# A change to a kernel

A Trainium2 kernel in Tile. Each change is traced through the code before it is run; then its result is given, and at the end why.

## The inputs

The reference program's inputs, by name, type and shape:

~~~text
x: float32 [1, 512, 512]
ctx_1024: float32 [1, 8192, 512]
itok_BxS_0_4095: int32 [1, 512]
itok_BxS2_1_4095: int32 [1, 8192]
L0_xattn_W_q: float32 [512, 512]
L0_xattn_b_q: float32 [512]
L0_xattn_W_kv: float32 [512, 1024]
L0_xattn_b_kv: float32 [1024]
L0_xattn_W_o: float32 [512, 512]
L0_xattn_b_o: float32 [512]
L0_attn_w_qkv: float32 [512, 1536]
L0_attn_w_o: float32 [512, 512]
L0_attn_log_scale: float32 [16]
L0_ffn_router_w: float32 [32, 512]
L0_ffn_router_bias: float32 [32]
L0_ffn_gate_w: float32 [32, 128, 512]
L0_ffn_up_w: float32 [32, 128, 512]
L0_ffn_down_w: float32 [32, 512, 128]
L0_ffn_sgate_w: float32 [512, 512]
L0_ffn_sup_w: float32 [512, 512]
L0_ffn_sdown_w: float32 [512, 512]
~~~

## The kernel

This version passes the check below. Parts that the changes do not touch are left out, as marked.

~~~python
import numpy as np
import concourse.bass as bass
import concourse.bacc as _bacc
import concourse.tile as tile
from concourse import mybir
from concourse.bass_utils import run_bass_kernel_spmd
F32 = mybir.dt.float32
F32R = mybir.dt.float32r
F16 = mybir.dt.float16
I32 = mybir.dt.int32
U32 = mybir.dt.uint32
AF = mybir.ActivationFunctionType
# ... lines 13 to 23 left out
E = 32
# ... lines 25 to 47 left out
NFLOAT = 8
NSLOT = E + NFLOAT
# ... lines 50 to 95 left out
        self.pool, self.bufs = pool, bufs
    def tile(self, shape, dtype, **kw):
        kw.setdefault("bufs", self.bufs)
        return self.pool.tile(shape, dtype, **kw)
class Kernel:
# ... lines 101 to 103 left out
    def pool(self, name, bufs=1, side="left", space=None):
# ... lines 105 to 132 left out
    def ln_stats(self, xs, pool):
# ... lines 134 to 145 left out
        for _ in range(4):
# ... lines 147 to 150 left out
    def lnT_chunk(self, c, xh, xl, x, pool, psum, tag, stats=None):
# ... lines 152 to 155 left out
        ps = psum.tile([128, 4, 128], F32, tag=tag, name="lnT")
        for kc in range(4):
            nc.tensor.transpose(ps[:, kc, :], xn[:, kc * 128:(kc + 1) * 128], self.ident)
# ... lines 159 to 167 left out
    def kpiece(self, c, kab, x, pool, w, bias, n=BT):
        hi, lo = c
        ps = pool.tile([128, 512], F32, tag="proj", name="kps")
        self.mm3(ps[:, :n], [(w[0][:, kc, x * 128:x * 128 + 128], w[1][:, kc, x * 128:x * 128 + 128],
                              hi[:, kc, :], lo[:, kc, :]) for kc in range(4)])
        self.nc.scalar.activation(kab[:, x // 2, x % 2, :], ps[:, :n], AF.Identity, bias=bias[:, x:x + 1])
    def krot(self, kab, cs, out, n=BT):
        for _ in self.krot_steps(kab, cs, out, n):
            pass
    def krot_steps(self, kab, cs, out, n=BT):
# ... lines 178 to 183 left out
        yield
        nc.vector.tensor_tensor(t2[:], kab[:], sin, ALU.mult)
        yield
        nc.vector.tensor_tensor(t1[:, :, 0, :], t1[:, :, 0, :], t2[:, :, 1, :], ALU.subtract)
        nc.vector.tensor_tensor(t1[:, :, 1, :], t1[:, :, 1, :], t2[:, :, 0, :], ALU.add)
        yield
# ... lines 190 to 208 left out
    def vpiece(self, c, cc, half, st):
# ... lines 210 to 212 left out
        ps, t = st[cc], slice(cc * 128, cc * 128 + 128)
        self.mm3(ps[:], [(hi[:, kc, t], lo[:, kc, t], self.wv[0][:, kc, :], self.wv[1][:, kc, :])
                         for kc in ((0, 1), (2, 3))[half]], start=half == 0, stop=half == 1)
        if half == 1:
            v = self.vpool.tile([128, 512], F32, tag="v", name="v", bufs=8)
            self.nc.scalar.copy(v[:], ps[:])
            st.setdefault("v", []).append(v)
# ... lines 220 to 265 left out
    def xattn(self):
# ... lines 267 to 276 left out
        with self.pool("pro") as pro, self.pool("prop", 4, space=PSUM) as prop:
            pos = pro.tile([128, 1280], I32, tag="s4", name="pos")
            nc.gpsimd.dma_start(pos[:, 0:768], t["ypos"][0:1, 0:768].to_broadcast([128, 768]))
            nc.gpsimd.dma_start(pos[:, 768:1280], t["xpos"].to_broadcast([128, 512]))
            x = []
            def load_x(c):
                x.append(pro.tile([128, 512], F32, tag="s0", name="x", bufs=4))
# ... lines 284 to 298 left out
            nc.vector.tensor_scalar(ang[:], pos[:], self.cst[:, C_FREQ:C_FREQ + 1], None, ALU.mult)
# ... lines 300 to 327 left out
            nc.sync.dma_start(qst[97:98, :, :], t["rows"][0:1, :].rearrange("o (h q) -> o h q", q=512))
            for k in ksts:
                nc.sync.dma_start(k[96:98, :, :], t["rows"][2:4, 0:4096].rearrange("o (h q) -> o h q", q=BT))
# ... lines 331 to 349 left out
        with self.pool("loop") as lp:
# ... lines 351 to 377 left out
            for b in range(nb):
# ... lines 379 to 395 left out
                for u in range(8):
# ... lines 397 to 424 left out
                    if has:
# ... lines 426 to 433 left out
                        if u >= 3:
                            next(steps, None)
# ... lines 436 to 477 left out
    def load_qkv(self, lo_eng=None, hi_eng=None):
        nc = self.nc
        self.wqkv = tuple(self.aw.tile([128, 4, 1536], F32R, name="wqkv" + s) for s in "hl")
        for kc in range(4):
            for s in range(3):
                raw = self.ow.tile([128, 1, 512], F32, tag="st", name="wqkv_raw", bufs=2)
                nc.sync.dma_start(raw[:, 0, :], self.t["wqkv"][:, kc, s * 512:s * 512 + 512])
                d = slice(s * 512, s * 512 + 512)
                self.split(self.wqkv[0][:, kc, d], self.wqkv[1][:, kc, d], raw[:, 0, :], lo_eng, hi_eng)
    def tables(self, pool):
        nc, t = self.nc, self.t
        pos = pool.tile([128, 1024], I32, tag="s3", name="cpos")
        for g in range(8):
            nc.gpsimd.dma_start(pos[16 * g:16 * g + 16, :], t["ypos"][g:g + 1, :].to_broadcast([16, 1024]))
        ang = pool.tile([128, 1024], F32, tag="s4", name="cang")
        nc.vector.tensor_scalar(ang[:], pos[:], self.cst[:, C_FREQ:C_FREQ + 1], None, ALU.mult)
# ... lines 494 to 512 left out
        ps = psum.tile([128, 512], F32, tag=tag, name="o")
# ... lines 514 to 520 left out
    def attn(self, gen):
# ... lines 522 to 526 left out
        at = atc.__enter__()
# ... lines 528 to 543 left out
        nc.sync.dma_start(qst[97:98, :, :], t["rows"][0:1, :].rearrange("o (h q) -> o h q", q=512))
        nc.sync.dma_start(kst[96:98, :, :], t["rows"][2:4, :].rearrange("o (h q) -> o h q", q=512))
# ... lines 546 to 549 left out
        with self.pool("atps", 2, space=PSUM) as psp:
# ... lines 551 to 554 left out
            for g in range(2):
# ... lines 556 to 558 left out
                for half in range(2):
                    tk = slice(half * 256, half * 256 + 256)
                    for w in range(2):
                        for ab in range(2):
                            o = w * 512 + (g * 2 + ab) * 128
                            self.mm3(ps[w][:, ab, tk], [(wh[:, kc, o:o + 128], wl[:, kc, o:o + 128],
                                                         xh[:, kc, tk], xl[:, kc, tk]) for kc in range(4)])
# ... lines 566 to 580 left out
            for c in range(4):
                ps = psp.tile([128, 512], F32, tag="o", name="v2ps")
                q = slice(c * 128, c * 128 + 128)
                self.mm3(ps[:], [(xh[:, kc, q], xl[:, kc, q], wh[:, kc, 1024:1536], wl[:, kc, 1024:1536])
                                 for kc in range(4)])
# ... lines 586 to 676 left out
    def xattn_general(self):
        tc, nc, t = self.tc, self.nc, self.t
        with (self.pool("gatt") as gp, self.pool("genp", 2, space=PSUM) as pp):
# ... lines 680 to 684 left out
            nc.sync.dma_start(kst[96:98, :, :], t["rows"][2:4, 0:4096].rearrange("o (h q) -> o h q", q=BT))
# ... lines 686 to 748 left out
            self.open_o("wo")
            self.load_qkv()
            self.OT = self.norm_split(pvo, pls, self.ow, pp, "proj", self.bv, None)
    def exp_exact(self, out, x, pool):
        nc = self.nc
        shp = list(x.shape)
        k = pool.tile(shp, F32, name="ex_k")
        r = pool.tile(shp, F32, name="ex_r")
        nc.vector.tensor_scalar(k[:], x[:], float(np.float32(1 / np.log(2.0))), MAGIC, ALU.mult, ALU.add)
        nc.vector.tensor_scalar(k[:], k[:], MAGIC, None, ALU.subtract)
        nc.vector.scalar_tensor_tensor(r[:], k[:], -LN2_HI, x[:], ALU.mult, ALU.add)
        nc.vector.scalar_tensor_tensor(r[:], k[:], -LN2_LO, r[:], ALU.mult, ALU.add)
        co = [1 / 5040, 1 / 720, 1 / 120, 1 / 24, 1 / 6, 0.5, 1.0]
        nc.vector.tensor_scalar(out[:], r[:], 1 / 40320, co[0], ALU.mult, ALU.add)
        for c in co[1:] + [1.0]:
            nc.vector.tensor_tensor(out[:], out[:], r[:], ALU.mult)
            nc.vector.tensor_scalar(out[:], out[:], c, None, ALU.add)
        nc.vector.tensor_scalar(k[:], k[:], 127.0, 8388608.0, ALU.add, ALU.mult)
        ki = pool.tile(shp, I32, name="ex_ki")
        nc.vector.tensor_copy(ki[:], k[:])
        nc.vector.tensor_tensor(out[:], out[:], ki[:].bitcast(F32), ALU.mult)
    def open_ring(self):
        self.rgc = self.pool("ring", side="right")
        self.rg = self.rgc.__enter__()
        self.ring = {}
        self.wq_next = 0
        for _ in range(RING):
            self.next_weights()
    def next_weights(self):
        i = self.wq_next
        if i >= len(ORDER):
            return
        self.wq_next += 1
        first = i % (RING + RING2) < RING
        w = (self.rg if first else self.rg2).tile([128, 3, 512], F32, tag="ew", name="ew",
                                                  bufs=RING if first else RING2)
        kind, e = ORDER[i]
        if kind == "f":
            self.nc.gpsimd.indirect_dma_start(
                w[:].rearrange("p i n -> p (i n)"), None, self.t["we"].rearrange("e p i n -> (e p) (i n)"),
                bass.IndirectOffsetOnAxis(ap=self.fidx[:, e:e + 1], axis=0))
        else:
            self.nc.sync.dma_start(w[:], self.t["we" if kind == "e" else "ws"][e])
        self.ring[kind, e] = w
    def moe(self):
        tc, nc, t = self.tc, self.nc, self.t
        x = self.x
        od = self.dpool.tile([NSLOT * 128, 512], F32, name="od")
        xd = self.dpool.tile([512, 512], F32, name="xd")
        IO = bass.IndirectOffsetOnAxis
        with self.pool("mo") as mo, self.pool("mop", 2, space=PSUM) as mp:
            rw = mo.tile([128, 4, 32], F32, name="rw")
            nc.sync.dma_start(rw[:], t["rw"])
            rb = mo.tile([128, 32], F32, name="rb")
            nc.sync.dma_start(rb[:], t["rb"].to_broadcast([128, 32]))
            rt = mo.tile([128, R_END], F16, name="rt")
            nc.sync.dma_start(rt[:], t["route"])
            xt = mo.tile([128, 4, 512], F32, name="xt3")
            lg = mo.tile([128, 4, 32], F32, name="lg")
            for c in range(4):
                q = slice(c * 128, c * 128 + 128)
                self.oproj_chunk(c, self.OT, self.wo, x[:, c, :], x[:, c, :], mp, "a")
                xn = mo.tile([128, 512], F32, tag="xn", name="xn3", bufs=2)
                mean, rstd = self.ln_stats([x[:, c, :]], mo)[0]
                nc.vector.tensor_scalar(xn[:], x[:, c, :], mean, rstd, ALU.subtract, ALU.mult)
                nc.sync.dma_start(xd[q, :], xn[:])
                ps = mp.tile([128, 4, 128], F32, tag="b", name="lnT3")
                for kc in range(4):
                    nc.tensor.transpose(ps[:, kc, :], xn[:, kc * 128:(kc + 1) * 128], self.ident)
                nc.scalar.copy(xt[:, :, q], ps[:])
                ps = mp.tile([128, 512], F32, tag="c", name="rps")
                for kc in range(4):
                    nc.tensor.matmul(ps[:, :32], xt[:, kc, q], rw[:, kc, :], start=kc == 0, stop=kc == 3)
                nc.vector.tensor_tensor(lg[:, c, :], ps[:, :32], rb[:], ALU.add)
            self.owc.__exit__(None, None, None)
            if "x2" in self.dbg:
                nc.sync.dma_start(self.dbg["x2"], x[:])
            rg2c = self.pool("ring2", side="right")
            self.rg2 = rg2c.__enter__()
            for _ in range(RING2):
# ... lines 829 to 842 stand in the diff
                nc.vector.tensor_tensor(h[:], h[:], gu[1][:], ALU.mult)
                return h
            def shared_down(k, h):
                w = self.ring["s", k]
                for c in range(4):
                    ps = mp.tile([128, 512], F32, tag="b", name="sd")
                    nc.tensor.matmul(ps[:], h[:, c * 128:c * 128 + 128], w[:, 2, :], start=True, stop=True)
                    nc.vector.tensor_tensor(x[:, c, :], x[:, c, :], ps[:], ALU.add)
                self.next_weights()
            B3 = [128, 4, 32]
            bc = lambda v: v.unsqueeze(2).to_broadcast(B3)
            sm = mo.tile([128, 3, 4], F32, name="sm")
            m8 = mo.tile([128, 4, 8], F32, name="m8")
            i8 = mo.tile([128, 4, 8], U32, name="i8")
            f8 = mo.tile([128, 4, 8], F32, name="f8")
            nc.vector.tensor_reduce(sm[:, 0, :], lg[:], AX.X, ALU.max)
            nc.vector.tensor_tensor(lg[:], lg[:], bc(sm[:, 0, :]), ALU.subtract)
            nc.scalar.activation(lg[:], lg[:], AF.Exp)
            nc.vector.tensor_reduce(sm[:, 1, :], lg[:], AX.X, ALU.add)
            nc.vector.reciprocal(sm[:, 1, :], sm[:, 1, :])
            nc.vector.tensor_tensor(lg[:], lg[:], bc(sm[:, 1, :]), ALU.mult)
            for c in range(4):
                nc.vector.max(m8[:, c, :], lg[:, c, :])
                nc.vector.max_index(i8[:, c, :], m8[:, c, :], lg[:, c, :])
            nc.vector.tensor_copy(f8[:], i8[:])
            oh = mo.tile([128, 4, 4, 32], F32, name="oh")
            iota = self.cst[:, C_IOTA:C_IOTA + 32]
            B4 = [128, 4, 4, 32]
            nc.vector.tensor_tensor(oh[:], iota.unsqueeze(1).unsqueeze(1).to_broadcast(B4),
                                    f8[:, :, 0:4].unsqueeze(3).to_broadcast(B4), ALU.is_equal)
            M = mo.tile([128, 4, 32], F32, name="M")
# ... lines 874 to 881 stand in the diff
            for c in range(4):
                for cc in range(c + 1):
                    nc.tensor.matmul(pos[:, c * 32:c * 32 + 32], lt if cc == c else ones, M16[:, cc, :],
                                     start=cc == 0, stop=cc == c)
            for c in range(4):
                nc.tensor.matmul(cnt, ones, M16[:, c, :], start=c == 0, stop=c == 3)
            posv = pos[:, 0:128].rearrange("p (c e) -> p c e", e=32)
            P1 = mo.tile([128, 4, 32], F32, name="P1")
            nc.vector.scalar_tensor_tensor(P1[:], posv, 1.0, M[:], ALU.add, ALU.mult)
            tok = self.cst[:, C_TOK:C_TOK + 4]
            slots = rt[:, R_SLOT:R_SLOT + 128]
            ixp = mp.tile([128, 512], F32, tag="c", name="ixp")
            idx = mo.tile([128, NSLOT], I32, name="idx")
            def onehot(s):
                o = mo.tile([128, 4, 128], F16, tag="o1", name="o1", bufs=4)
                for c in range(4):
                    src = P1[:, c, s:s + 1] if s < E else self.fl[:, c, s - E:s - E + 1]
                    nc.vector.tensor_scalar(o[:, c, :], slots, src, tok[:, c:c + 1], ALU.is_equal, ALU.mult)
                nc.vector.tensor_tensor(o[:, 0:2, :], o[:, 0:2, :], o[:, 2:4, :], ALU.add)
                nc.vector.tensor_tensor(o[:, 0, :], o[:, 0, :], o[:, 1, :], ALU.add)
                oht[s] = o
            def dispatch(i, n=1):
                for s in range(i, i + n):
                    nc.tensor.matmul(ixp[:, s:s + 1], oht[s][:, 0, :], ones[:, 0:1], start=True, stop=True)
                nc.vector.tensor_copy(idx[:, i:i + n], ixp[:, i:i + n])
                for s in range(i, i + n):
                    xg[s] = mo.tile([128, 512], F32, tag="xg", name="xg", bufs=4)
                    nc.gpsimd.indirect_dma_start(xg[s][:], None, xd[:], IO(ap=idx[:, s:s + 1], axis=0))
            def floats():
                pad = mo.tile([128, 2, 48], F32, name="pad")
# ... lines 912 to 969 stand in the diff
                ps = mp.tile([128, 4, 128], F32, tag="a", name="xTp")
                for kc in range(4):
                    nc.tensor.transpose(ps[:, kc, :], xg[i][:, kc * 128:kc * 128 + 128], self.ident)
                xT[i] = mo.tile([128, 4, 128], F32, tag="xT", name="xT", bufs=3)
                nc.scalar.copy(xT[i][:], ps[:])
            def wts(i):
                return self.ring[("e", i) if i < E else ("f", i - E)]
            def gateup(i):
                w = wts(i)
                ps = mp.tile([128, 2, 128], F32, tag="b", name="gu")
                for kc in range(4):
                    nc.tensor.matmul(ps[:], xT[i][:, kc, :], w[:, 0:2, kc * 128:kc * 128 + 128],
                                     start=kc == 0, stop=kc == 3)
                hh[i] = mo.tile([128, 128], F32, tag="hh", name="hh", bufs=2)
                nc.scalar.activation(hh[i][:], ps[:, 0, :], AF.Silu)
                nc.vector.tensor_tensor(hh[i][:], hh[i][:], ps[:, 1, :], ALU.mult)
            def htr(i):
                ps = mp.tile([128, 512], F32, tag="c", name="hTp")
                nc.tensor.transpose(ps[:, 0:128], hh[i][:], self.ident)
                hT[i] = mo.tile([128, 128], F32, tag="hT", name="hT", bufs=2)
                nc.vector.tensor_copy(hT[i][:], ps[:, 0:128])
            def down(i):
                ps = mp.tile([128, 512], F32, tag="d", name="dn")
                nc.tensor.matmul(ps[:], hT[i][:], wts(i)[:, 2, :], start=True, stop=True)
                o = mo.tile([128, 512], F32, tag="ot", name="ot", bufs=3)
# ... lines 995 to 1009 stand in the diff
            for i in range(NSLOT):
                gateup(i)
                if i + 2 < NSLOT:
# ... lines 1013 to 1035 stand in the diff
        self.rgc.__exit__(None, None, None)
        self.xpc.__exit__(None, None, None)
    def ffn(self):
        tc, nc, t = self.tc, self.nc, self.t
        x = self.x
        with (self.pool("ff") as ff, self.pool("ffw", 2) as fw,
              self.pool("ffp", 2, space=PSUM) as fp):
            xh = ff.tile([128, 4, 512], F32R, name="xh3")
            xl = ff.tile([128, 4, 512], F32R, name="xl3")
            self.oln(self.OT, self.wo, x, xh, xl, ff, fp)
            self.owc.__exit__(None, None, None)
            if "x2" in self.dbg:
                nc.sync.dma_start(self.dbg["x2"], x[:])
            rw = ff.tile([128, 4, 32], F32, name="rw")
            nc.sync.dma_start(rw[:], t["rw"])
            rb = ff.tile([128, 32], F32, name="rb")
            nc.sync.dma_start(rb[:], t["rb"].to_broadcast([128, 32]))
            xt = ff.tile([128, 4, 512], F32, name="xt3")
            nc.vector.tensor_tensor(xt[:], xh[:].bitcast(F32), xl[:].bitcast(F32), ALU.add)
            W = ff.tile([128, 4, 32], F32, name="W")
            wd = self.dpool.tile([32, 512], F32, tag="wd", name="wd")
            wt = ff.tile([32, 512], F32, name="wt")
            for c in range(4):
                q = slice(c * 128, c * 128 + 128)
                ps = fp.tile([128, 512], F32, tag="tr", name="rps")
                for kc in range(4):
                    nc.tensor.matmul(ps[:, :32], xt[:, kc, q], rw[:, kc, :], start=kc == 0, stop=kc == 3)
                lg = ff.tile([128, 32], F32, tag="lg", name="lg", bufs=2)
                nc.vector.tensor_tensor(lg[:], ps[:, :32], rb[:], ALU.add)
                m8 = ff.tile([128, 8], F32, tag="m8", name="m8", bufs=2)
                i8 = ff.tile([128, 8], U32, tag="i8", name="i8", bufs=2)
                f8 = ff.tile([128, 8], F32, tag="f8", name="f8", bufs=2)
                sm = ff.tile([128, 4], F32, tag="sm", name="sm", bufs=2)
                nc.vector.tensor_reduce(sm[:, 0:1], lg[:], AX.X, ALU.max)
                nc.vector.tensor_scalar(sm[:, 0:1], sm[:, 0:1], -1.0, None, ALU.mult)
                ex = ff.tile([128, 32], F32, tag="ex", name="ex", bufs=2)
                nc.scalar.activation(ex[:], lg[:], AF.Exp, bias=sm[:, 0:1], accum_out=sm[:, 1:2])
                nc.vector.reciprocal(sm[:, 1:2], sm[:, 1:2])
                nc.vector.tensor_scalar(ex[:], ex[:], sm[:, 1:2], None, ALU.mult)
                nc.vector.max(m8[:], ex[:])
                nc.vector.max_index(i8[:], m8[:], ex[:])
                nc.vector.tensor_copy(f8[:], i8[:])
                nc.vector.tensor_reduce(sm[:, 2:3], m8[:, 0:4], AX.X, ALU.add)
                nc.vector.tensor_scalar(sm[:, 2:3], sm[:, 2:3], 1e-12, None, ALU.max)
                nc.vector.reciprocal(sm[:, 2:3], sm[:, 2:3])
                nc.vector.tensor_scalar(m8[:, 0:4], m8[:, 0:4], sm[:, 2:3], None, ALU.mult)
                iota = self.cst[:, C_IOTA:C_IOTA + 32]
                tmp = ff.tile([128, 32], F32, tag="tmp", name="tmp", bufs=2)
                for k in range(4):
                    dst = W[:, c, :] if k == 0 else tmp[:]
                    nc.vector.tensor_scalar(dst, iota, f8[:, k:k + 1], m8[:, k:k + 1], ALU.is_equal, ALU.mult)
                    if k:
                        nc.vector.tensor_tensor(W[:, c, :], W[:, c, :], tmp[:], ALU.add)
                ps = fp.tile([128, 512], F32, tag="tr", name="wtps")
                nc.tensor.transpose(ps[0:32, 0:128], W[:, c, :], self.ident)
                nc.scalar.copy(wt[:, q], ps[0:32, 0:128])
            nc.sync.dma_start(wd[:], wt[:])
            foc = self.pool("ffo", space=PSUM)
            fo = foc.__enter__()
            outs = [fo.tile([128, 512], F32, name=f"fo{c}") for c in range(4)]
            for e in range(-4, E):
                first, last = e == -4, e == E - 1
                wgt = fw.tile([128, 3, 512], F32, tag="ew", name="ew")
                nc.sync.dma_start(wgt[:], t["we"][e] if e >= 0 else t["ws"][e + 4])
                wh = fw.tile([128, 3, 512], F32R, tag="ewh", name="ewh")
                wl = fw.tile([128, 3, 512], F32R, tag="ewl", name="ewl")
                for i in range(3):
                    self.split(wh[:, i, :], wl[:, i, :], wgt[:, i, :])
                gu = []
                for i in range(2):
                    ps = fp.tile([128, 512], F32, tag="tr" if i else "o", name="gu")
                    self.mm3(ps[:], [(wh[:, i, kc * 128:kc * 128 + 128], wl[:, i, kc * 128:kc * 128 + 128],
                                      xh[:, kc, :], xl[:, kc, :]) for kc in range(4)])
                    gu.append(ps)
                sg = fw.tile([128, 512], F32, tag="sg", name="sg")
                nc.scalar.activation(sg[:], gu[0][:], AF.Silu)
                hh = fw.tile([128, 512], F32, tag="hh", name="hh")
                nc.vector.tensor_tensor(hh[:], gu[1][:], sg[:], ALU.mult)
                if e >= 0:
                    wb = fw.tile([128, 512], F32, tag="wb", name="wb")
# ... lines 1116 to 1136 left out
def layout(x, ctx_1024, itok_BxS_0_4095, itok_BxS2_1_4095, L0_xattn_W_q, L0_xattn_b_q, L0_xattn_W_kv,
# ... lines 1138 to 1144 left out
    sg, su, sd = (a(v).reshape(-1, 512) for v in (L0_ffn_sgate_w, L0_ffn_sup_w, L0_ffn_sdown_w))
# ... lines 1146 to 1148 left out
    ws = np.stack([ex(sg.reshape(4, 128, 512)), ex(su.reshape(4, 128, 512)), sd.T.reshape(4, 128, 512)], 2)
    return {
        "cst": _consts(), "cst2": _consts2(), "rows": _rows(), "mask": _mask(), "route": _route(),
# ... lines 1152 to 1176 left out
~~~

## The check

Each version is built for the chip and then run in the instruction-level simulator with its race detector on. The run must end, and the outputs must be finite and agree with the reference within bounds. A version can fail by a data race, a semaphore race, a deadlock, NaN or inf, wrong values, a read of memory that it has not written, or a refusal by the build. The simulator fills memory that was never written with NaN and refuses most reads of bytes that still belong to an earlier tile. Tile gives a tile its slot at its first write; tiles of one tag take their slots in the order in which the code first writes them, while other ready work may be reordered; a deadlock over slots is found when the kernel is built. The race detector takes semaphore waits and drains, with what follows from them, as order. Queue order serves between TensorE's matmuls and transposes, except in the row-tile case below; on another engine it does not order a compute instruction's write after an earlier compute instruction's read, whatever the distance. It also counts as data races, when nothing orders them, two engines on one PSUM bank and 32-partition quadrant, reads included; two matmuls from different row tiles of one tiling mode into one bank and quadrant; and two Pool instructions in which different Q7 cores both read or both write the same 16 partitions, the cores being counted from each operand's start partition. A wait on an engine's compute instruction covers its earlier compute instructions. Most reads of SBUF or PSUM bytes last written under another tensor's name are refused, padding included.

## Change 1, to the kernel above

~~~diff
--- before.py
+++ after.py
@@ -829,14 +829,13 @@
                 self.next_weights()
             order = tc.manual_schedule()
             order.__enter__()
-            def shared_up(k):
+            def shared_up(k, i):
                 w = self.ring["s", k]
-                gu = [mp.tile([128, 512], F32, tag="a", name="sg"), mp.tile([128, 512], F32, tag="a", name="su")]
-                for i in range(2):
-                    for kc in range(4):
-                        nc.tensor.matmul(gu[i][:], w[:, i, kc * 128:kc * 128 + 128], xt[:, kc, :],
-                                         start=kc == 0, stop=kc == 3)
-                return gu
+                ps = mp.tile([128, 512], F32, tag="a", name="sgu")
+                for kc in range(4):
+                    nc.tensor.matmul(ps[:], w[:, i, kc * 128:kc * 128 + 128], xt[:, kc, :],
+                                     start=kc == 0, stop=kc == 3)
+                return ps
             def shared_h(gu):
                 h = mo.tile([128, 512], F32, tag="sh", name="sh", bufs=2)
                 nc.scalar.activation(h[:], gu[0][:], AF.Silu)
@@ -874,8 +873,7 @@
             nc.vector.tensor_reduce(M[:], oh[:].rearrange("p c k e -> p c e k"), AX.X, ALU.add)
             M16 = mo.tile([128, 4, 32], F16, name="M16")
             nc.vector.tensor_copy(M16[:], M[:])
-            gu = shared_up(0)
-            h0 = shared_h(gu)
+            gu0 = [shared_up(0, 0)]
             pos = mp.tile([128, 512], F32, tag="c", name="pos")
             cnt = pos[:, 128:160]
             ones, lt = rt[:, R_ONE:R_ONE + 128], rt[:, R_LT:R_LT + 128]
@@ -912,58 +910,86 @@
                 nc.gpsimd.memset(pad[:], 0.0)
                 X = mo.tile([128, 4, 32], F32, name="X")
                 xx, base, ba = X[:, 0, :], X[:, 1, :], X[:, 2, :]
+                yield
                 nc.vector.tensor_scalar(xx, cnt, 128.5, None, ALU.is_gt)
                 for v in (256.5, 384.5):
                     nc.vector.scalar_tensor_tensor(xx, cnt, v, xx, ALU.is_gt, ALU.add)
+                yield
                 nc.vector.tensor_copy(pad[:, 0, 16:48], xx)
                 a = 0
                 for sh in (1, 2, 4, 8, 16):
                     nc.vector.tensor_tensor(pad[:, 1 - a, 16:48], pad[:, a, 16:48], pad[:, a, 16 - sh:48 - sh], ALU.add)
                     a = 1 - a
                 incl = pad[:, a, 16:48]
+                yield
                 nc.vector.tensor_scalar(self.good[:, 2:3], incl[:, 31:32], NFLOAT + 0.5, None, ALU.is_lt)
+                yield
                 nc.vector.tensor_tensor(base, incl, xx, ALU.subtract)
+                yield
                 nc.vector.scalar_tensor_tensor(ba, base, 128.0, self.cst[:, C_ALT:C_ALT + 32], ALU.mult, ALU.add)
                 slot = mo.tile([128, 4, 32], F32, name="slot")
+                yield
                 nc.vector.scalar_tensor_tensor(slot[:], posv, 127.5, ba.unsqueeze(1).to_broadcast(B3),
                                                ALU.is_gt, ALU.mult)
+                yield
                 nc.vector.tensor_tensor(slot[:], slot[:], posv, ALU.add)
                 e128 = X[:, 3, :]
+                yield
                 nc.vector.tensor_scalar(e128, iota, 128.0, None, ALU.mult)
+                yield
                 nc.vector.tensor_tensor(slot[:], slot[:], e128.unsqueeze(1).to_broadcast(B3), ALU.add)
                 EF = mo.tile([128, NFLOAT, 32], F32, name="EF")
                 E2 = mo.tile([128, NFLOAT, 32], F32, name="E2")
                 F3 = [128, NFLOAT, 32]
                 fn = iota[:, 0:NFLOAT].unsqueeze(2).to_broadcast(F3)
+                yield
                 nc.vector.tensor_tensor(EF[:], base.unsqueeze(1).to_broadcast(F3), fn, ALU.is_le)
+                yield
                 nc.vector.tensor_tensor(E2[:], incl.unsqueeze(1).to_broadcast(F3), fn, ALU.is_gt)
+                yield
                 nc.vector.tensor_tensor(EF[:], EF[:], E2[:], ALU.mult)
+                yield
                 nc.vector.tensor_tensor(E2[:], EF[:], e128.unsqueeze(1).to_broadcast(F3), ALU.mult)
                 fi = mo.tile([128, 2, NFLOAT], F32, name="fi")
+                yield
                 nc.vector.tensor_reduce(fi[:, 0, :], E2[:], AX.X, ALU.add)
                 self.fidx = mo.tile([128, NFLOAT], I32, name="fidx")
+                yield
                 nc.vector.tensor_scalar(self.fidx[:], fi[:, 0, :], self.cst[:, C_PART:C_PART + 1], None, ALU.add)
+                yield
                 nc.vector.tensor_scalar(fi[:, 1, :], iota[:, 0:NFLOAT], 128.0, 128.0 * E, ALU.mult, ALU.add)
                 sl1 = mo.tile([128, 4, 32], F32, name="sl1")
+                yield
                 nc.vector.scalar_tensor_tensor(sl1[:], slot[:], 1.0, M[:], ALU.add, ALU.mult)
                 tmp = mo.tile([128, 4, NFLOAT, 32], F32, name="ftmp")
                 F4 = [128, 4, NFLOAT, 32]
+                yield
                 nc.vector.tensor_tensor(tmp[:], sl1[:].unsqueeze(2).to_broadcast(F4),
                                         EF[:].unsqueeze(1).to_broadcast(F4), ALU.mult)
                 self.fl = mo.tile([128, 4, NFLOAT], F32, name="fl")
+                yield
                 nc.vector.tensor_reduce(self.fl[:], tmp[:], AX.X, ALU.add)
+                yield
                 nc.vector.tensor_tensor(self.fl[:], self.fl[:],
                                         fi[:, 1:2, :].to_broadcast([128, 4, NFLOAT]), ALU.subtract)
                 tm = tmp[:, :, 0:4, :]
+                yield
                 nc.vector.tensor_tensor(tm, oh[:], slot[:].unsqueeze(2).to_broadcast(B4), ALU.mult)
                 gs = mo.tile([128, 4, 4], F32, name="gslot")
+                yield
                 nc.vector.tensor_reduce(gs[:], tm, AX.X, ALU.add)
+                yield
                 nc.vector.tensor_scalar(gs[:], gs[:], 0.0, NSLOT * 128.0 - 1, ALU.max, ALU.min)
                 self.gidx = mo.tile([128, 4, 4], I32, name="gidx")
+                yield
                 nc.vector.tensor_copy(self.gidx[:], gs[:])
+                yield
                 nc.vector.tensor_reduce(sm[:, 2, :], m8[:, :, 0:4], AX.X, ALU.add)
+                yield
                 nc.vector.tensor_scalar(sm[:, 2, :], sm[:, 2, :], 1e-12, None, ALU.max)
+                yield
                 nc.vector.reciprocal(sm[:, 2, :], sm[:, 2, :])
+                yield
                 nc.vector.tensor_tensor(m8[:], m8[:], sm[:, 2, :].unsqueeze(2).to_broadcast([128, 4, 8]), ALU.mult)
             oht, xg, xT, hh, hT = {}, {}, {}, {}, {}
             def transp(i):
@@ -995,15 +1021,19 @@
                 nc.scalar.copy(o[:], ps[:])
                 nc.sync.dma_start(od[i * 128:i * 128 + 128, :], o[:])
                 self.next_weights()
-            for i in range(4):
-                onehot(i)
+            later = floats()
+            gu0.append(shared_up(0, 1))
+            onehot(0)
+            h0 = shared_h(gu0)
+            onehot(1)
             dispatch(0, 2)
             shared_down(0, h0)
+            onehot(2)
+            onehot(3)
             dispatch(2, 2)
             onehot(4)
-            gu = shared_up(1)
-            floats()
-            h1 = shared_h(gu)
+            gu1 = [shared_up(1, 0), shared_up(1, 1)]
+            h1 = shared_h(gu1)
             transp(0)
             transp(1)
             shared_down(1, h1)
@@ -1013,23 +1043,36 @@
                     transp(i + 2)
                 if i + 4 < NSLOT:
                     dispatch(i + 4)
-                if i + 5 < NSLOT:
-                    onehot(i + 5)
                 if i:
                     down(i - 1)
                 htr(i)
+                if i + 5 < NSLOT:
+                    onehot(i + 5)
+                for _ in range(6):
+                    next(later, None)
             down(NSLOT - 1)
             gk = {}
-            for c in range(4):
+            def rows(c):
                 for k in range(4):
                     gk[c, k] = mo.tile([128, 512], F32, tag="gk", name="gk", bufs=8)
                     nc.gpsimd.indirect_dma_start(gk[c, k][:], None, od[:], IO(ap=self.gidx[:, c, k:k + 1], axis=0))
-            for k in (2, 3):
-                shared_down(k, shared_h(shared_up(k)))
-            for c in range(4):
+            def combine(c):
                 for k in range(4):
                     nc.vector.scalar_tensor_tensor(x[:, c, :], gk[c, k][:], m8[:, c, k:k + 1], x[:, c, :],
                                                    ALU.mult, ALU.add)
+            rows(0)
+            rows(1)
+            h2 = shared_h([shared_up(2, 0), shared_up(2, 1)])
+            combine(0)
+            rows(2)
+            shared_down(2, h2)
+            combine(1)
+            rows(3)
+            h3 = shared_h([shared_up(3, 0), shared_up(3, 1)])
+            combine(2)
+            combine(3)
+            shared_down(3, h3)
+            for c in range(4):
                 nc.sync.dma_start(t["out"][c * 128:c * 128 + 128, :], x[:, c, :])
             order.__exit__(None, None, None)
             rg2c.__exit__(None, None, None)
~~~

### Trace

1. The diff, in order.
 - `shared_up(k, i)` now writes one tag "a" PSUM tile per call, one of gate or up.
 - `gu0 = [shared_up(0, 0)]` stands before `pos`; `h0` moves later.
 - `floats()` becomes a generator. It touches `pad`, `X`, `slot`, `EF`, `fidx`, `fl`, `gidx`, `sm`, `m8`, and reads `cnt` and `posv` in PSUM tile `pos` (tag "c").
 - The prologue makes `later = floats()`, then interleaves `onehot`, `shared_h`, `dispatch` and `shared_down`; `floats()` is no longer run whole before the loop.
 - In the loop `onehot(i + 5)` moves after `htr(i)`, followed by six `next(later, None)`.
 - The tail is split into `rows`, `combine` and shared experts 2 and 3.

2. Tag "a", two slots. `gu0[0]` and `gu0[1]` fill both and `shared_h(gu0)` reads both before the next "a" tile. `gu1` takes two more and `h1` reads them before `transp(0)`. Each later pair is read by its `shared_h` before another is needed. Each tile is 2 KiB per partition, one bank, and its four matmuls run with `start=kc == 0` in a bank of its own. Interleaving with `pos` does not touch that bank. This closes.

3. SBUF rings in the prologue.
 - "o1" has bufs=4: one-hots 0 to 3 fill it, and `onehot(4)` follows `dispatch(0, 2)`, which read 0 and 1. In trip 0 `dispatch(4)` precedes `onehot(5)`, which takes the slot of 1.
 - "xg" has bufs=4: 0 to 3 are loaded, and `dispatch(4)` in trip 0 reuses xg[0], already read by `transp(0)`.
 - "xT" has bufs=3: `transp(3)` in trip 1 follows `gateup(0)`, the last reader of xT[0].
 These close.

4. Does anything read results of `later` too early? The body has just over 30 yields; at six per trip it is exhausted by about trip 5 of 40. `self.fl` is first read by `onehot(32)` in trip 27. `gidx` and the scaled `m8` are read only after the loop. `fidx` is read by `next_weights` for kind "f". It is written about three trips in. The lines defining `ORDER` are left out, so the exact trip of the first "f" is not shown; nothing rests on it here.

5. Tag "c" comes next. The pool is `self.pool("mop", 2, space=PSUM)`, and "a", "b", "c" and "d" at two one-bank slots each make the 8 banks of 2 KiB, which matches the PSUM size in the Trainium skill's "PSUM — Partial Sum Buffer". So "c" has exactly two slots. The `rps` tiles are finished: the `lg` add reads each. Then, in code order, the tiles are `pos`, `ixp`, and one `hTp` per `htr(i)`.

6. Lifetime of `ixp`: its first write is in `dispatch(0, 2)`. Then `dispatch(i + 4)` writes and reads it as far as s = 39, in trip 35. It holds one slot throughout.

7. Lifetime of `pos` before the change: `floats()` ran whole ahead of the loop, so `cnt` and `posv` had their last reads before `htr(0)`, and `hTp` cycled through that one slot. After the change, `later = floats()` runs no line of the body. The reads come with the `next` calls:
 - next 1: `pad` memset only.
 - next 2: `xx` from `cnt`, three reads.
 - next 3: `pad` copy and prefix sums. next 4: `good`. next 5: `base`. next 6: `ba`.
 - next 7: `slot` from `posv`, the first call of trip 1.
 - next 8: `nc.vector.tensor_tensor(slot[:], slot[:], posv, ALU.add)`, the last reader of `pos`.

8. Trip 0 by hand: `gateup(0)` (tag "b"), `transp(2)` (tag "a"), `dispatch(4)` (existing `ixp`), no `down`, then `htr(0)`. `nc.tensor.transpose(ps[:, 0:128], hh[i][:], self.ident)` is the first write of a new "c" tile and needs a slot. One is `ixp`, live to trip 35; the other is `pos`, whose `cnt` reads come later in trip 0 and whose last `posv` read is next 8 in trip 1, after `htr(1)` too. Neither is free.

9. Could the `cnt` and `posv` reads be moved ahead of `htr(0)`? They depend only on `pos`, `cst`, `pad` and `X`, so free reordering would allow it. But this section is inside `order = tc.manual_schedule()`, entered before `shared_up` and left after the output stores. The name and the hand interleaving by `yield` indicate that code order is kept there. With that order the transpose in `htr(0)` waits for the release of `pos`, and the release waits for instructions placed after it. The cycle holds whatever the data or timing. The semantics of `manual_schedule` are not printed, which is the only opening.

10. Does a third slot exist? The `mp.tile` calls for "c" pass no `bufs`, so the pool's 2 applies. All 8 banks are assigned among the four tags, so the count cannot be larger.

11. Tail: "gk" has bufs=8. `rows(0)` and `rows(1)` fill it, `combine(0)` consumes four before `rows(2)`, and `combine(1)` four before `rows(3)`. `shared_down(2)` and `shared_down(3)` add into `x` on the same Vector stream as `combine`, and all adds precede the `out` stores. `h2` and `h3` are "sh" tiles with two buffers, each read by its own `shared_down`. The sum is the same set of terms. No fault here.

12. Weighing: the prologue, the rings and the tail close. The stretched lifetime of `pos` across `htr(0)` and `htr(1)`, with `ixp` in the other "c" slot, leaves `hTp` without a slot in the kept order. It would be met at build, ahead of any simulation. The forecast is a deadlock over the slots of tag "c".

Verdict before the run: it deadlocks (chance of passing: 7 in 100).

### Result

The version deadlocked.

~~~text
DeadlockException: Deadlock detected!
Tile hTp_10649 (needed by I-10650, InstMatmult from kernel.py::1014) is waiting for a slot of tag 'c' of pool 'mop' (bufs=2); all of that tag's slots are held by ixp_10506, pos_10489.
If the tiles on a line above must be live at the same time, raise bufs= for their tag or give some of them another tag.
  line 1215, in kernel: with tile.TileContext(nc) as tc:
~~~

## Trying a fix

Steps 7 to 9 found this. `hTp_10649`, first written by the transpose of `htr(0)`, finds tag 'c' (bufs=2) held by `ixp_10506` and `pos_10489`. A repair must complete eight `next` calls on `later`, through the last `posv` read, before `htr(0)`.

~~~diff
--- before.py
+++ after.py
@@ -1034,4 +1034,6 @@
             onehot(4)
             gu1 = [shared_up(1, 0), shared_up(1, 1)]
+            for _ in range(8):
+                next(later)
             h1 = shared_h(gu1)
             transp(0)
~~~

Call eight issues the add that reads `posv` last, so `pos` can be released before `htr(0)`; `ixp` keeps its slot and the `hTp` tiles cycle through the other. The remaining steps stay spread over the loop, and `fidx` is written earlier, in trip 1. No tile or space is added. The residual risk is a semaphore or data race in the reordered tail, which the build deadlock hid; its rings close by count. Chance of passing: 88 in 100.

The patched version passed the check.

The pass confirms that ending the reads of `pos` before `htr(0)` removes the cycle, and that no second fault shows in the tail; the patched version was not run on a chip. The patch cures the fault for the check. It gives up spreading the first eight steps of `floats()` over the loop. "must complete eight `next` calls" is too narrow: reading `cnt` and `posv` from SBUF instead would also free `pos`.

## Why change 1 failed

The code order that the builder kept here closes the cycle, under the slot rule of the check's text: a tile gets its slot at its first write, and tiles of one tag are first written in the order in which the code writes them. A slot therefore has to come free through instructions that do not wait for the tile that needs it.

Before the change `floats()` ran whole ahead of the loop, so every read of `pos` stood before the first `hTp`, and that protected the same `htr` line.

On a chip. The build stops while the instructions are being ordered, so no program exists and nothing reaches a chip.

The trace in hindsight. The forecast was right, and by the true cause: step 8 decided it, on the slot count from step 5 and the read times listed in step 7.

Step 4 is false in "just over 30 yields": `floats()` has 28 yields, so the 29th `next` ends it, in trip 4 counting from 0, which "by about trip 5" still covers. The conclusion there stands, since `self.fl` is first read by `onehot(32)` in trip 27.

Step 9 rested on a reading of `manual_schedule`, whose lines are not printed. The result bears it out: the builder did not move the `pos` reads ahead of the transpose. Step 4 left open when the first "f" weights are fetched; the runs do not show the trip, but the patched version passed with `fidx` written in trip 1.

To carry over. When work that reads a tile is moved later in a section whose code order is kept, find that tile's new last reader and check that no tile of the same tag, first written before that reader in code order, needs its slot.
